# A change to a kernel

A Trainium2 kernel in Tile for eight cores. Each change is traced through the code before it is run; then its result is given, and at the end why.

## The inputs

From the reference program:

~~~python
kernel_name = 'mk_adaln_d1_jaxref_r8_b2a806'
~~~

The reference program's inputs, by name, type and shape, before any split over the cores:

~~~text
L0_attn_hidden_states: bfloat16 [2, 512, 512]
L0_attn_Wq: bfloat16 [512, 4096]
L0_attn_bq: bfloat16 [4096]
L0_attn_Wk: bfloat16 [512, 1024]
L0_attn_bk: bfloat16 [1024]
L0_attn_Wv: bfloat16 [512, 1024]
L0_attn_bv: bfloat16 [1024]
L0_attn_Wo: bfloat16 [4096, 512]
L0_attn_bo: bfloat16 [512]
L0_ffn_gate_w: bfloat16 [8, 512]
L0_ffn_base_w: bfloat16 [512, 512]
L0_ffn_base_b: bfloat16 [512]
L0_ffn_lora_A: bfloat16 [8, 16, 512]
L0_ffn_lora_B: bfloat16 [8, 512, 16]
L0_c: bfloat16 [2, 512]
L0_wmod: bfloat16 [512, 3072]
~~~

## The kernel

This version passes the check below.

~~~python
import contextlib
import numpy as np
import ml_dtypes
import concourse.bass as bass
import concourse.tile as tile
from concourse import mybir
from concourse.libnrt import (
    PhysicalAddress,
    get_dma_mask_from_physical,
    logical_to_physical_core_id,
)
BF = mybir.dt.bfloat16
F32 = mybir.dt.float32
ACTF = mybir.ActivationFunctionType
ALU = mybir.AluOpType
AX = mybir.AxisListType
ENG = mybir.EngineType
EPS = 1e-5
NH = 8
QS = 128.0 ** -0.5
BIG = 3.0e38
def input_shard_spec():
    hd = ("core_b", "hbm")
    return {
        "L0_attn_hidden_states": ("core_a", None, None),
        "L0_c": ("core_a", None),
        "L0_attn_Wq": (None, hd),
        "L0_attn_bq": (hd,),
        "L0_attn_Wk": (None, hd),
        "L0_attn_bk": (hd,),
        "L0_attn_Wv": (None, hd),
        "L0_attn_bv": (hd,),
        "L0_attn_Wo": (hd, None),
    }
def _tables():
    half = 64
    inv = 1.0 / 10000.0 ** (np.arange(half, dtype=np.float32) / half)
    ang = np.arange(512, dtype=np.float32)[None, :] * inv[:, None].astype(np.float32)
    c, s = np.cos(ang), np.sin(ang)
    bf = ml_dtypes.bfloat16
    ident = np.eye(128, dtype=np.float32)
    mask = np.where(np.arange(128)[None, :] <= np.arange(128)[:, None], 0.0, 1e30)
    cs = np.concatenate([np.concatenate([c, c]), np.concatenate([s, -s])], axis=1)
    mk = np.concatenate([np.zeros((128, 384)), mask], axis=1)
    return ident.astype(bf), cs.astype(bf), mk.astype(bf)
def kernel(tc, ins, outs):
    nc = tc.nc
    x, out = ins["L0_attn_hidden_states"], outs[0]
    ident_np, cs_np, mask_np = _tables()
    ident_d = nc.inline_tensor(ident_np, name="ident_d")
    cs_d = nc.inline_tensor(cs_np, name="cs_d")
    mask_d = nc.inline_tensor(mask_np, name="mask_d")
    with contextlib.ExitStack() as st:
        cst = st.enter_context(tc.sbuf_pool(name="cst", bufs=1))
        wk = st.enter_context(tc.sbuf_pool(name="wk", bufs=3))
        pw = st.enter_context(tc.sbuf_pool(name="pw", bufs=4))
        sm = st.enter_context(tc.sbuf_pool(name="sm", bufs=4))
        pss = st.enter_context(tc.psum_pool(name="pss", bufs=3))
        pst = st.enter_context(tc.psum_pool(name="pst", bufs=2))
        psa = st.enter_context(tc.psum_pool(name="psa", bufs=1))
        cpb = psa.tile([128, 512], F32, name="cpb")
        acc = [psa.tile([128, 2, 256], F32, name=f"acc{n}") for n in range(2)]
        def tp_half():
            return pst.tile([128, 512], BF, name="tp")
        pid = nc.sync.partition_id()
        xt = cst.tile([128, 4, 512], BF, name="xt")
        xi = x[0].rearrange("(i p) d -> p i d", p=128)
        c_rows = cst.tile([4, 128], BF, name="c_rows")
        ident = cst.tile([128, 128], BF, name="ident")
        wm1 = cst.tile([128, 2, 4, 2, 256], BF, name="wm1")
        cs = cst.tile([128, 1024], BF, name="cs")
        maskt = cst.tile([128, 512], BF, name="maskt")
        wkt = cst.tile([128, 4, 256], BF, name="wkt")
        wqt = cst.tile([128, 4, 1024], BF, name="wqt")
        wvt = cst.tile([128, 4, 256], BF, name="wvt")
        b_rows = cst.tile([20, 128], BF, name="b_rows")
        wmod_v = ins["L0_wmod"].rearrange("(k p) n -> p k n", p=128)
        wq_v = ins["L0_attn_Wq"].rearrange("(k p) n -> p k n", p=128)
        nc.sync.dma_start(out=xt[:, 0, :], in_=xi[:, 0])
        nc.scalar.dma_start(out=c_rows[:], in_=ins["L0_c"][0].rearrange("(k p) -> k p", p=128))
        nc.scalar.dma_start(out=ident[:], in_=ident_d[:, :])
        nc.sync.dma_start(out=xt[:, 1, :], in_=xi[:, 1])
        nc.sync.dma_start(out=xt[:, 2:4, :], in_=xi[:, 2:4])
        nc.scalar.dma_start(out=wm1[:, 0, :, 0], in_=wmod_v[:, :, 0:256])
        nc.scalar.dma_start(out=wm1[:, 0, :, 1], in_=wmod_v[:, :, 512:768])
        nc.sync.dma_start(out=wm1[:, 1, :, 0], in_=wmod_v[:, :, 256:512])
        nc.sync.dma_start(out=wm1[:, 1, :, 1], in_=wmod_v[:, :, 768:1024])
        nc.sync.dma_start(out=wkt[:], in_=ins["L0_attn_Wk"].rearrange("(k p) n -> p k n", p=128))
        nc.sync.dma_start(out=wqt[:, :, 0:256], in_=wq_v[:, :, 0:256])
        nc.sync.dma_start(out=cs[:], in_=cs_d[:, :])
        nc.sync.dma_start(out=wvt[:], in_=ins["L0_attn_Wv"].rearrange("(k p) n -> p k n", p=128))
        for name, lo, n in (("L0_attn_bq", 0, 8), ("L0_attn_bk", 8, 2), ("L0_attn_bv", 10, 2),
                            ("L0_attn_bo", 12, 4), ("L0_ffn_base_b", 16, 4)):
            nc.gpsimd.dma_start(out=b_rows[lo:lo + n, :], in_=ins[name].rearrange("(k p) -> k p", p=128))
        nc.gpsimd.dma_start(out=maskt[:], in_=mask_d[:, :])
        nc.sync.dma_start(out=wqt[:, :, 256:1024], in_=wq_v[:, :, 256:1024])
        wm2 = cst.tile([128, 4, 2048], BF, name="wm2")
        nc.sync.dma_start(out=wm2[:], in_=wmod_v[:, :, 1024:3072])
        wot = cst.tile([128, 8, 512], BF, name="wot")
        nc.sync.dma_start(out=wot[:], in_=ins["L0_attn_Wo"].rearrange("(h p) n -> p h n", p=128))
        bw = cst.tile([128, 4, 512], BF, name="bw")
        nc.sync.dma_start(out=bw[:], in_=ins["L0_ffn_base_w"].rearrange("(o p) d -> p o d", p=128))
        la = cst.tile([128, 512], BF, name="la")
        nc.sync.dma_start(out=la[:], in_=ins["L0_ffn_lora_A"].rearrange("e r d -> (e r) d"))
        gw = cst.tile([8, 512], BF, name="gw")
        nc.sync.dma_start(out=gw[:], in_=ins["L0_ffn_gate_w"][:, :])
        lb = cst.tile([128, 4, 8, 16], BF, name="lb")
        for o in range(4):
            nc.sync.dma_start(out=lb[:, o], in_=ins["L0_ffn_lora_B"].rearrange("e (o p) r -> p o e r", p=128)[:, o])
        xo = cst.tile([64, 2, 512], BF, name="xo")
        for g in range(2):
            nc.sync.dma_start(out=xo[:, g, :],
                              in_=x[0, bass.ds((pid % 4) * 64 + (256 if g == 0 else 0), 64), :])
        C, S = cs[:, 0:512], cs[:, 512:1024]
        epst = cst.tile([128, 1], F32, name="epst")
        nc.vector.memset(epst[:], EPS)
        oneb = cst.tile([128, 128], BF, name="oneb")
        nc.vector.memset(oneb[:], 1.0 / 512.0)
        nc.scalar.preload_act_table_set("natural_log_exp_and_others")
        tx = [cst.tile([128, 4, 4, 64], BF, name=f"tx{g}") for g in range(2)]
        rx = [cst.tile([128, 4, 4, 64], BF, name=f"rx{g}") for g in range(2)]
        ysend = [cst.tile([64, 512], BF, name=f"ysend{g}") for g in range(2)]
        yall = [cst.tile([64, 8, 512], BF, name=f"yall{g}") for g in range(2)]
        ms = tc.manual_schedule()
        ms.__enter__()
        mv = cst.tile([128, 4, 2], F32, name="mv")
        rs = cst.tile([128, 4], F32, name="rs")
        silT = cst.tile([128, 4], BF, name="silT")
        xn = cst.tile([128, 4, 512], BF, name="xn")
        hT = cst.tile([128, 4, 512], BF, name="hT")
        def stats(i):
            stt = sm.tile([128, 6], F32, name="stt")
            nc.vector.bn_stats(stt[:], xt[:, i, :])
            nc.vector.bn_aggr(mv[:, i, :], stt[:])
        def rstd(i):
            nc.scalar.activation(rs[:, i:i + 2], mv[:, i:i + 2, 1], ACTF.Ln, bias=epst[:])
            nc.scalar.activation(rs[:, i:i + 2], rs[:, i:i + 2], ACTF.Exp, scale=-0.5)
        def norm(i):
            nc.vector.tensor_scalar(xn[:, i, :], xt[:, i, :], mv[:, i, 0:1], rs[:, i:i + 1],
                                    ALU.subtract, ALU.mult)
        def warm(n):
            for _ in range(n):
                nc.tensor.matmul(cpb[:, 0:128], lhsT=oneb[:], rhs=oneb[:], start=True, stop=True)
        hps = [pss.tile([128, 2, 512], BF, name="ps") for _ in range(2)]
        def xtrans(i):
            for k in range(4):
                nc.tensor.transpose(hps[k % 2][:, k // 2, i * 128:(i + 1) * 128],
                                    xn[:, i, k * 128:(k + 1) * 128], ident[:])
        warm(30)
        cT = tp_half()
        nc.tensor.transpose(cT[:, 0:4], c_rows[:], ident[0:4, 0:4])
        warm(16)
        e_c = sm.tile([128, 4], F32, name="e_c")
        nmr = cst.tile([128, 1], F32, name="nmr")
        nc.scalar.activation(e_c[:], cT[:, 0:4], ACTF.Exp, scale=-1.0)
        stats(0)
        stats(1)
        rstd(0)
        stats(2)
        stats(3)
        rstd(2)
        nc.vector.tensor_scalar_add(e_c[:], e_c[:], 1.0)
        nc.vector.reciprocal(e_c[:], e_c[:])
        nc.vector.tensor_tensor(silT[:], cT[:, 0:4], e_c[:], ALU.mult)
        norm(0)
        nc.vector.scalar_tensor_tensor(nmr[:], mv[:, 2, 0:1], -1.0, rs[:, 2:3], ALU.mult, ALU.mult)
        nc.scalar.activation(xn[:, 2, :], xt[:, 2, :], ACTF.Identity, bias=nmr[:], scale=rs[:, 2:3])
        norm(1)
        norm(3)
        warm(8)
        sac = cst.tile([128, 2, 2, 2], F32, name="sac")
        mods = [pss.tile([128, 4], F32, name="ps"), pst.tile([128, 4], F32, name="tp")]
        def mod1(f):
            for j in range(4):
                for k in range(4):
                    nc.tensor.matmul(mods[f][:, j:j + 1],
                                     lhsT=wm1[:, f, k, j // 2, (j % 2) * 128:(j % 2 + 1) * 128],
                                     rhs=silT[:, k:k + 1], start=(k == 0), stop=(k == 3))
            nc.vector.tensor_copy(sac[:, f, 0], mods[f][:, 0:2])
            nc.vector.tensor_scalar_add(sac[:, f, 1], mods[f][:, 2:4], 1.0)
        def hT_dve(k):
            nc.vector.tensor_scalar(hT[:, k, :], hps[k % 2][:, k // 2, :], sac[:, k // 2, 1, k % 2:k % 2 + 1],
                                    sac[:, k // 2, 0, k % 2:k % 2 + 1], ALU.mult, ALU.add)
        def hT_act(k):
            nc.scalar.activation(hT[:, k, :], hps[k % 2][:, k // 2, :], ACTF.Identity,
                                 bias=sac[:, k // 2, 0, k % 2:k % 2 + 1], scale=sac[:, k // 2, 1, k % 2:k % 2 + 1])
        xtrans(0)
        mod1(0)
        xtrans(1)
        xtrans(3)
        xtrans(2)
        hT_dve(0)
        hT_act(1)
        mod1(1)
        hT_dve(2)
        hT_act(3)
        bp = tp_half()
        nc.tensor.transpose(bp[:, 0:20], b_rows[:], ident[0:20, 0:20])
        bT = cst.tile([128, 20], F32, name="bT")
        nc.vector.tensor_copy(bT[:], bp[:, 0:20])
        bqs = cst.tile([128, 8], F32, name="bqs")
        nc.vector.tensor_scalar_mul(bqs[:], bT[:, 0:8], -QS)
        region = [ms]
        def manual(*engines):
            if region:
                region.pop().__exit__(None, None, None)
            if engines:
                region.append(tc.manual_schedule(engines=set(engines)))
                region[0].__enter__()
        kr = cst.tile([128, 2, 512], BF, name="kr")
        qr = cst.tile([128, NH, 512], BF, name="qr")
        vt = cst.tile([128, 4, 2, 128], BF, name="vt")
        class Rope:
            def __init__(self, dst, ps, bias, scale):
                self.dst, self.ps, self.bias, self.scale = dst, ps, bias, scale
                self.tiles()
            def tiles(self, pool=None):
                self.qb, self.t1, self.t2 = [(pool or wk).tile([128, 512], BF, name=n + "0" * bool(pool))
                                             for n in ("qb", "t1", "t2")]
            def evac(self):
                nc.scalar.activation(self.qb[:], self.ps, ACTF.Identity, bias=self.bias, scale=self.scale)
            def cos(self, e, c=slice(0, 512)):
                e.tensor_tensor(self.t1[:, c], self.qb[:, c], C[:, c], ALU.mult)
            def sin(self, c=slice(0, 512)):
                for d, o in (slice(0, 64), slice(64, 128)), (slice(64, 128), slice(0, 64)):
                    nc.vector.tensor_tensor(self.t2[d, c], self.qb[o, c], S[o, c], ALU.mult)
            def add(self, e, c=slice(0, 512)):
                e.tensor_tensor(self.dst[:, c], self.t1[:, c], self.t2[:, c], ALU.add)
            def steps(self, fast=False):
                def first():
                    self.evac()
                    self.cos(nc.gpsimd)
                def second():
                    self.sin()
                    self.add(nc.vector if fast else nc.gpsimd)
                return [first, second]
        def proj(wt, col, pool):
            ps = pool.tile([128, 512], F32, name="ps" if pool is pss else "tp")
            for k in range(4):
                nc.tensor.matmul(ps[:], lhsT=wt[:, k, col:col + 128], rhs=hT[:, k, :],
                                 start=(k == 0), stop=(k == 3))
            return ps
        def proj_k(g, pool=pss):
            ps = proj(wkt, g * 128, pool)
            return Rope(kr[:, g, :], ps[:], bT[:, 8 + g:9 + g], 1.0)
        def proj_q(h, pool=pss):
            ps = proj(wqt, h * 128, pool)
            return Rope(qr[:, h, :], ps[:], bqs[:, h:h + 1], -QS)
        def proj_v(i2, pool=pss):
            ps = pool.tile([128, 512], F32, name="ps" if pool is pss else "tp")
            for i in (2 * i2, 2 * i2 + 1):
                for k in range(4):
                    nc.tensor.matmul(ps[:, (i % 2) * 256:(i % 2 + 1) * 256],
                                     lhsT=hT[:, k, i * 128:(i + 1) * 128], rhs=wvt[:, k, :],
                                     start=(k == 0), stop=(k == 3))
            def evac():
                nc.scalar.copy(vt[:, 2 * i2:2 * i2 + 2, :, :], ps[:].rearrange("p (i g n) -> p i g n", i=2, g=2))
            return [evac]
        mdx = cst.tile([128, 16], F32, name="mdx")
        gabo = cst.tile([128, 4], F32, name="gabo")
        gbb = cst.tile([128, 4], F32, name="gbb")
        bwT = cst.tile([128, 4, 512], BF, name="bwT")
        lgT = cst.tile([128, 4, 136], BF, name="lgT")
        lbT = cst.tile([128, 512], BF, name="lbT")
        gbv = cst.tile([128, 4], F32, name="gbv")
        cbs = cst.tile([128, 4, 33], BF, name="cbs")
        nc.gpsimd.memset(cbs[:], 0.0)
        one1 = cst.tile([33, 128], BF, name="one1")
        nc.gpsimd.memset(one1[:], 1.0)
        rowb = cst.tile([33, 512], BF, name="rowb")
        rowg = cst.tile([33, 136], BF, name="rowg")
        ga2 = cst.tile([64, 136], F32, name="ga2")
        mp = cpb[:, 272:288]
        def mod2_mm(part):
            for j in range(part * 4, part * 4 + 4):
                for k in range(4):
                    nc.tensor.matmul(mp[:, j:j + 1], lhsT=wm2[:, k, j * 128:(j + 1) * 128],
                                     rhs=silT[:, k:k + 1], start=(k == 0), stop=(k == 3))
        m2 = cst.tile([128, 16], F32, name="m2")
        gbd = cst.tile([128, 4, 128], BF, name="gbd")
        sg = cst.tile([128, 16], F32, name="sg")
        ab = cst.tile([128, 16], F32, name="ab")
        def mod2(part):
            e = nc.vector
            if part == 0:
                e.tensor_copy(m2[:], mp)
            if part == 1:
                e.tensor_scalar(sg[:], m2[:], 0.0, 0.5, ALU.is_ge, ALU.subtract)
            if part == 2:
                e.tensor_tensor(ab[:], sg[:], m2[:], ALU.mult)
                e.tensor_scalar(ab[:], ab[:], 0.125, 4.0, ALU.max, ALU.mult)
            if part == 3:
                e.tensor_tensor(mdx[:], ab[:], sg[:], ALU.mult)
            if part in (4, 5):
                for o in (2 * part - 8, 2 * part - 7):
                    e.tensor_scalar_mul(gbd[:, o, :], ident[:], mdx[:, 12 + o:13 + o])
            if part == 6:
                e = nc.gpsimd
                e.tensor_tensor(gabo[:], mdx[:, 0:4], bT[:, 12:16], ALU.mult)
                e.tensor_tensor(gbb[:], mdx[:, 12:16], bT[:, 16:20], ALU.mult)
                e.tensor_copy(mdx[:, 4:8], m2[:, 4:8])
                e.tensor_scalar_add(mdx[:, 8:12], m2[:, 8:12], 1.0)
                e.tensor_copy(cbs[:, :, 0], mdx[:, 8:12])
                e.tensor_copy(cbs[:, :, 32], mdx[:, 4:8])
        later = []
        def const_bw(k, copy):
            tp = pst.tile([128, 512], F32, name="tp")
            for o in range(4):
                nc.tensor.matmul(tp[:, o * 128:(o + 1) * 128], lhsT=bw[:, o, k * 128:(k + 1) * 128],
                                 rhs=gbd[:, o, :], start=(o == 0), stop=(o == 3))
            later.append(lambda: copy(bwT[:, k, :], tp[:]))
        def const_lora():
            tp = pst.tile([128, 544], BF, name="tp")
            for k in range(4):
                nc.tensor.transpose(tp[:, k * 128:(k + 1) * 128], la[:, k * 128:(k + 1) * 128], ident[:])
                nc.tensor.transpose(tp[:, 512 + k * 8:520 + k * 8], gw[:, k * 128:(k + 1) * 128], ident[0:8, 0:8])
            def rest():
                nc.vector.tensor_copy(lgT[:, :, 0:128], tp[:, 0:512].rearrange("p (k e) -> p k e", k=4))
                nc.vector.tensor_copy(lgT[:, :, 128:136], tp[:, 512:544].rearrange("p (k e) -> p k e", k=4))
            later.append(rest)
        def const_lb():
            tp = pst.tile([128, 512], F32, name="tp")
            for o in range(4):
                nc.tensor.matmul(tp[:, o * 128:(o + 1) * 128], lhsT=lb[:, o].rearrange("p e r -> p (e r)"),
                                 rhs=gbd[:, o, :], start=(o == 0), stop=(o == 3))
            later.append(lambda: nc.scalar.mul(lbT[:], tp[:], 2.0))
        def const_rowg():
            tp = pst.tile([128, 136], F32, name="tp")
            for k in range(4):
                nc.tensor.matmul(tp[0:33, :], lhsT=cbs[:, k, :], rhs=lgT[:, k, :], start=(k == 0), stop=(k == 3))
            later.append(lambda: nc.vector.tensor_copy(rowg[:], tp[0:33, :]))
        def const_rowb():
            tp = pst.tile([128, 512], F32, name="tp")
            for k in range(4):
                nc.tensor.matmul(tp[0:33, :], lhsT=cbs[:, k, :], rhs=bwT[:, k, :], start=(k == 0), stop=(k == 3))
            later.append(lambda: nc.vector.tensor_copy(rowb[:], tp[0:33, :]))
        def const_rep():
            tp = pst.tile([128, 144], F32, name="tp")
            nc.tensor.matmul(tp[0:64, 0:136], lhsT=one1[32:33, 0:64], rhs=rowg[32:33, :], start=True, stop=True)
            for o in range(4):
                nc.tensor.matmul(tp[:, 136 + o:137 + o], lhsT=rowb[32:33, o * 128:(o + 1) * 128],
                                 rhs=one1[32:33, 0:1], start=True, stop=True)
            def rest():
                nc.vector.tensor_copy(ga2[:], tp[0:64, 0:136])
                nc.vector.tensor_tensor(gbv[:], tp[:, 136:140], gbb[:], ALU.add)
            later.append(rest)
        class Unit:
            def __init__(self, h, tiles, grp):
                self.h, self.tiles, self.grp = h, tiles, grp
            def scores(self):
                h, g = self.h, self.h // 4
                n = len(self.tiles)
                self.off = [0] * n
                for a in range(1, n):
                    self.off[a] = self.off[a - 1] + (self.tiles[a - 1] + 1) * 128
                self.tot = self.off[-1] + (self.tiles[-1] + 1) * 128
                self.nm = sm.tile([128, 2], F32, name="nm")
                self.sl = sm.tile([128, 2], F32, name="sl")
                self.pr = pw.tile([128, 512], BF, name="pr")
                self.sp = pss.tile([128, 512], F32, name="ps")
                for a, i in enumerate(self.tiles):
                    L = (i + 1) * 128
                    nc.tensor.matmul(self.sp[:, self.off[a]:self.off[a] + L],
                                     lhsT=qr[:, h, i * 128:(i + 1) * 128], rhs=kr[:, g, 0:L],
                                     start=True, stop=True)
            def rowmax(self, a):
                L = (self.tiles[a] + 1) * 128
                s = self.sp[:, self.off[a]:self.off[a] + L]
                nc.vector.tensor_tensor_reduce(s, s, maskt[:, 512 - L:512], 1.0, BIG, ALU.add, ALU.min,
                                               self.nm[:, a:a + 1])
            def exp(self):
                for a, i in enumerate(self.tiles):
                    p = slice(self.off[a], self.off[a] + (i + 1) * 128)
                    nc.scalar.activation(self.pr[:, p], self.sp[:, p], ACTF.Exp, scale=-1.0,
                                         bias=self.nm[:, a:a + 1], accum_out=self.sl[:, a:a + 1])
            def recip(self):
                n = len(self.tiles)
                nc.vector.reciprocal(self.sl[:, 0:n], self.sl[:, 0:n])
            def norm(self):
                for a, i in enumerate(self.tiles):
                    p = self.pr[:, self.off[a]:self.off[a] + (i + 1) * 128]
                    if i == 0:
                        nc.gpsimd.tensor_tensor(p, p, self.sl[:, a:a + 1].broadcast_to([128, (i + 1) * 128]), ALU.mult)
                    else:
                        nc.vector.tensor_scalar_mul(p, p, self.sl[:, a:a + 1])
            def transp_mm(self):
                self.tp = pst.tile([128, 512], BF, name="tp")
                self.pt = pw.tile([128, 512], BF, name="pt")
                at = [0, 1, 2, 3] if len(self.tiles) == 1 else [1, 2, 0]
                for j in range(self.tot // 128):
                    nc.tensor.transpose(self.tp[:, at[j] * 128:(at[j] + 1) * 128],
                                        self.pr[:, j * 128:(j + 1) * 128], ident[:])
            def transp_evac(self, act=False):
                copy = nc.scalar.copy if act else nc.vector.tensor_copy
                copy(self.pt[:, 0:self.tot], self.tp[:, 0:self.tot])
            def pv(self, extra=False):
                h, g = self.h, self.h // 4
                self.cp = cpb[:, 0:256] if not extra else pss.tile([128, 256], F32, name="ps")[:]
                if len(self.tiles) == 1:
                    i = self.tiles[0]
                    for j in range(i + 1):
                        nc.tensor.matmul(self.cp[:, (i % 2) * 128:(i % 2 + 1) * 128], lhsT=vt[:, j, g, :],
                                         rhs=self.pt[:, j * 128:(j + 1) * 128], start=(j == 0), stop=(j == i))
                else:
                    nc.tensor.matmul(self.cp, lhsT=vt[:, 0, g, :], rhs=self.pt[:, 0:256], start=True, stop=False)
                    nc.tensor.matmul(self.cp[:, 128:256], lhsT=vt[:, 1, g, :], rhs=self.pt[:, 256:384],
                                     start=False, stop=True)
        ctx = {}
        def ctx_evac(u):
            g = u.h // 4
            c = wk.tile([128, 256], BF, name="ctx")
            nc.scalar.activation(c[:], u.cp, ACTF.Identity, bias=bT[:, 10 + g:11 + g])
            ctx[u.h] = c
        def wo(h):
            for n in (2, 3, 0, 1) if h == NH - 1 else range(4):
                nc.tensor.matmul(acc[n // 2][:, n % 2, :], lhsT=wot[:, h, n * 128:(n + 1) * 128], rhs=ctx[h][:],
                                 start=(h == 0 and n % 2 == 0), stop=(h == NH - 1 and n % 2 == 1))
        def acc_evac(g):
            for n in range(4):
                src = acc[n // 2][:, n % 2, :].rearrange("p (j t) -> p j t", j=4)
                if n < 2:
                    nc.scalar.activation(tx[g][:, :, n, :], src, ACTF.Copy, scale=mdx[:, n:n + 1])
                else:
                    nc.vector.tensor_scalar_mul(tx[g][:, :, n, :], src, mdx[:, n:n + 1])
        with tc.collective(replica_groups=[list(range(8))], sems=5,
                           shared_outs=[r[:] for r in rx] + [y[:] for y in yall]) as cc:
            def arms():
                for arm in tc.SwitchCoreId([ENG.Pool]):
                    chip = arm.logical - arm.logical % 8
                    yield arm, arm.logical % 8, [
                        logical_to_physical_core_id(chip + r, arm.node_id_4) for r in range(8)]
            def dst_of(arm, phys, ap, sem):
                pa = PhysicalAddress.from_phys(phys, node_id=arm.node_id_4)
                return bass.Dst(ap, rid=pa.rid, pnc=pa.pnc, write_sem=sem.sem)
            def exchange(g):
                for arm, me, phys in arms():
                    b, s = me // 4, me % 4
                    cc.remote_dma_fused([
                        bass.RemoteDMATransfer(
                            dma_engine_mask=0xF << (4 * (s ^ j)), src=tx[g][:, j],
                            dst=dst_of(arm, phys[4 * b + j], rx[g][:, s], cc.sems[g]))
                        for j in range(4)])
                cc.wait_inc(cc.sems[g], 16, acquire=[rx[g][:]])
            def y_sem(g, me):
                return cc.sems[2 + g + (me >= 4 and g)]
            def send_y(g):
                for arm, me, phys in arms():
                    if me:
                        cc.remote_dma_fused([bass.RemoteDMATransfer(
                            dma_engine_mask=get_dma_mask_from_physical(phys[me], phys[0]), src=ysend[g][:],
                            dst=dst_of(arm, phys[0], yall[g][:, me], y_sem(g, me)))])
            def wait_y(g, ranks=range(1, 8)):
                for arm, me, phys in arms():
                    if not me:
                        cc.wait_inc(y_sem(g, ranks[0]), sum(
                            get_dma_mask_from_physical(phys[r], phys[0]).bit_count() for r in ranks),
                            acquire=[yall[g][:, ranks[0]:ranks[-1] + 1]])
            def chain(g):
                xp = [pst.tile([128, 2, 64], F32, name="tp") for _ in range(2)]
                for k in range(4):
                    nc.tensor.matmul(xp[k // 2][:, k % 2, :], lhsT=xo[:, g, k * 128:(k + 1) * 128],
                                     rhs=ident[0:64, 0:64], start=(k % 2 == 0), stop=False)
                for f in range(2):
                    for s in range(4):
                        nc.tensor.matmul(xp[f][:].rearrange("p k t -> p (k t)"), lhsT=ident[:],
                                         rhs=rx[g][:, s, 2 * f:2 * f + 2].rearrange("p k t -> p (k t)"),
                                         start=False, stop=(s == 3))
                def bck(ap, n=4):
                    return ap.rearrange("p (k o) -> p k o", o=1).broadcast_to([128, n, 64])
                x1 = sm.tile([128, 4, 64], BF, name="x1")
                for f in range(2):
                    nc.vector.tensor_tensor(x1[:, 2 * f:2 * f + 2], xp[f][:], bck(gabo[:, 2 * f:2 * f + 2], 2), ALU.add)
                sq = sm.tile([128, 4, 64], BF, name="sq")
                for f in range(2):
                    h = slice(2 * f, 2 * f + 2)
                    nc.vector.tensor_tensor(sq[:, h], x1[:, h], x1[:, h], ALU.mult)
                x1s = sm.tile([128, 4, 64], BF, name="x1s")
                nc.gpsimd.tensor_tensor(x1s[:], x1[:], bck(mdx[:, 8:12]), ALU.mult)
                x1c = sm.tile([128, 4, 64], BF, name="x1c")
                nc.gpsimd.tensor_tensor(x1c[:], x1[:], bck(gbv[:]), ALU.add)
                yield
                stp = pst.tile([64, 1], F32, name="tp")
                for k in range(4):
                    nc.tensor.matmul(stp[:], lhsT=x1[:, k, :], rhs=oneb[:, 0:1], start=(k == 0), stop=(k == 3))
                sqp = pst.tile([64, 128], F32, name="tp")
                for k in range(4):
                    nc.tensor.matmul(sqp[0:1, 64:128], lhsT=oneb[:, 0:1], rhs=x1[:, k, :],
                                     start=(k == 0), stop=(k == 3))
                for k in range(4):
                    nc.tensor.matmul(sqp[:, 0:1], lhsT=sq[:, k, :], rhs=oneb[:, 0:1], start=(k == 0), stop=(k == 3))
                nm = sm.tile([64, 1], F32, name="nm_")
                nc.vector.tensor_scalar_mul(nm[:], stp[:], -1.0)
                epm = sm.tile([64, 1], F32, name="epm")
                nc.vector.tensor_scalar(epm[:], stp[:], nm[:], EPS, ALU.mult, ALU.add)
                nmr_ = sm.tile([1, 64], BF, name="nmr_")
                nc.vector.tensor_scalar_mul(nmr_[:], sqp[0:1, 64:128], -1.0)
                rstd = sm.tile([64, 1], F32, name="rstd")
                nc.scalar.activation(rstd[:], sqp[:, 0:1], ACTF.Ln, bias=epm[:])
                nc.scalar.activation(rstd[:], rstd[:], ACTF.Exp, scale=-0.5)
                yield
                gp = pss.tile([128, 136], F32, name="ps")
                for k in range(4):
                    nc.tensor.matmul(gp[0:64, :], lhsT=x1s[:, k, :], rhs=lgT[:, k, :], start=(k == 0), stop=False)
                nc.tensor.matmul(gp[0:64, :], lhsT=nmr_[:], rhs=rowg[0:1, :], start=False, stop=True)
                rp = pss.tile([64, 512], F32, name="ps")
                for k in range(4):
                    nc.tensor.matmul(rp[:, k * 128:(k + 1) * 128], lhsT=x1c[:, k, :], rhs=ident[:],
                                     start=(k == 0), stop=(k == 3))
                rr = sm.tile([64, 512], F32, name="rr")
                nc.scalar.copy(rr[:], rp[:])
                yb = pss.tile([64, 512], F32, name="ps")
                yield
                for k in range(4):
                    nc.tensor.matmul(yb[:], lhsT=x1s[:, k, :], rhs=bwT[:, k, :], start=(k == 0), stop=False)
                nc.tensor.matmul(yb[:], lhsT=nmr_[:], rhs=rowb[0:1, :], start=False, stop=True)
                lg = sm.tile([64, 8], F32, name="lg")
                nc.vector.scalar_tensor_tensor(lg[:], gp[0:64, 128:136], rstd[:], ga2[:, 128:136], ALU.mult, ALU.add)
                low = sm.tile([64, 128], F32, name="low")
                nc.vector.scalar_tensor_tensor(low[:], gp[0:64, 0:128], rstd[:], ga2[:, 0:128], ALU.mult, ALU.add)
                m8 = sm.tile([64, 8], F32, name="m8")
                nc.vector.max(m8[:], lg[:])
                nm1 = sm.tile([64, 1], F32, name="nm1")
                nc.vector.tensor_scalar_mul(nm1[:], m8[:, 0:1], -1.0)
                ex = sm.tile([64, 8], F32, name="ex")
                nc.scalar.activation(ex[:], lg[:], ACTF.Exp, bias=nm1[:])
                def bcr(ap):
                    return ap.rearrange("p (e o) -> p e o", o=1).broadcast_to([64, 8, 16])
                ml = sm.tile([64, 8, 16], F32, name="ml")
                nc.vector.scalar_tensor_tensor(ml[:], bcr(lg[:]), m8[:, 1:2], low[:].rearrange("p (e r) -> p e r", e=8),
                                               ALU.is_ge, ALU.mult)
                lw = sm.tile([64, 8, 16], BF, name="lw")
                nc.vector.tensor_tensor(lw[:], ml[:], bcr(ex[:]), ALU.mult)
                yield
                tp = tp_half()
                nc.tensor.transpose(tp[:, 0:64], lw[:].rearrange("p e r -> p (e r)"), ident[0:64, 0:64])
                lwT = sm.tile([128, 64], BF, name="lwT")
                nc.scalar.copy(lwT[:], tp[:, 0:64])
                wg = sm.tile([64, 8], F32, name="wg")
                ws = sm.tile([64, 1], F32, name="ws")
                nc.vector.scalar_tensor_tensor(wg[:], lg[:], m8[:, 1:2], ex[:], ALU.is_ge, ALU.mult, accum_out=ws[:])
                rb = sm.tile([64, 512], F32, name="rb")
                if g:
                    nc.vector.scalar_tensor_tensor(rb[:], yb[:], rstd[:], rr[:], ALU.mult, ALU.add)
                else:
                    yr = sm.tile([64, 512], F32, name="yr")
                    nc.scalar.mul(yr[:], yb[:], rstd[:])
                nc.vector.reciprocal(ws[:], ws[:])
                yield
                yl = pss.tile([64, 512], F32, name="ps")
                nc.tensor.matmul(yl[:], lhsT=lwT[:], rhs=lbT[:], start=True, stop=True)
                if g:
                    nc.vector.scalar_tensor_tensor(ysend[g][:], yl[:], ws[:], rb[:], ALU.mult, ALU.add)
                else:
                    ys = sm.tile([64, 512], F32, name="ys")
                    nc.scalar.mul(ys[:], yl[:], ws[:])
                    nc.gpsimd.tensor_tensor(rb[:], yr[:], rr[:], ALU.add)
                    nc.gpsimd.tensor_tensor(ysend[g][:], ys[:], rb[:], ALU.add)
                send_y(g)
            adds = []
            def flush():
                for f in list(adds):
                    f.pop(0)()
                    if not f:
                        adds.remove(f)
            ua = [Unit(h, [i], 0) for h in range(NH) for i in (3, 2)]
            ub = [Unit(h, [1, 0], 1) for h in range(NH)]
            units = ua + ub
            NU = len(units)
            ua = [Unit(h, [i], 0) for h in range(NH) for i in (3, 2)]
            ub = [Unit(h, [1, 0], 1) for h in range(NH)]
            units = ua + ub
            NU = len(units)
            lo, hi = slice(0, 256), slice(256, 512)
            k0 = proj_k(0)
            k0.evac()
            k0.cos(nc.vector)
            k0.sin()
            q0 = proj_q(0)
            q0.tiles(cst)
            q0.evac()
            q0.cos(nc.vector, hi)
            k0.add(nc.vector)
            q0.sin(hi)
            q1 = proj_q(1)
            q1.evac()
            q1.cos(nc.gpsimd)
            q0.add(nc.vector, hi)
            v0 = proj_v(0, pst)
            units[0].scores()
            q1.sin()
            q1.add(nc.gpsimd)
            v0[0]()
            def q0_low():
                q0.cos(nc.gpsimd, lo)
                q0.sin(lo)
                q0.add(nc.gpsimd, lo)
            def consts(t):
                if t == 9:
                    const_lora()
                if 13 <= t < 17:
                    const_bw(t - 13, nc.vector.tensor_copy if t % 2 else nc.scalar.copy)
                if t == 17:
                    const_lb()
                if t == 18:
                    const_rowg()
                if t == 20:
                    const_rowb()
                if t == 22:
                    const_rep()
            def last_of_head(t):
                return 0 <= t < NU and units[t].tiles[0] != 3
            def pv(t, extra=False):
                if 0 <= t < NU:
                    units[t].pv(extra)
                    if last_of_head(t):
                        ctx_evac(units[t])
            def wo_of(t):
                if last_of_head(t):
                    u = units[t]
                    wo(u.h)
                    if u.h == NH - 1:
                        acc_evac(u.grp)
                        exchange(u.grp)
            def loop(t):
                if t + 1 < NU:
                    units[t + 1].scores()
                pv(t - 4)
                if 2 <= t:
                    units[t - 2].transp_mm()
                if t in (1, 3):
                    adds.append(proj_v(1, pst) if t == 1 else proj_k(1, pst).steps())
                if t % 2 == 0 and t // 2 + 2 < NH:
                    adds.append(proj_q(t // 2 + 2, pss if t else pst).steps(t == 10))
                if t == 13:
                    adds.append([q0_low])
                olds = later[:]
                del later[:]
                units[t].rowmax(0)
                if 1 <= t:
                    units[t - 1].recip()
                if len(units[t].tiles) == 2:
                    units[t].rowmax(1)
                units[t].exp()
                for f in olds:
                    f()
                if 1 <= t:
                    units[t - 1].norm()
                if 2 <= t:
                    units[t - 2].transp_evac(units[t - 2].tiles == ([2] if t < 10 else [3]))
                flush()
                wo_of(t - 5)
                consts(t)
                for part in {4: (0,), 5: (1, 2), 6: (3,)}.get(t, ()):
                    mod2_mm(part)
                if 6 <= t < 13:
                    later.append(lambda: mod2(t - 6))
            for t in range(NU):
                loop(t)
            ch = [chain(0), chain(1)]
            def pv_evac(u, extra=False):
                units[u].pv(extra)
                ctx_evac(units[u])
            pv_evac(20)
            units[23].recip()
            for f in later:
                f()
            units[23].norm()
            units[22].transp_mm()
            units[22].transp_evac()
            pv_evac(21, True)
            wo_of(19)
            units[23].transp_mm()
            units[23].transp_evac()
            pv_evac(22)
            wo_of(20)
            pv_evac(23, True)
            wo_of(21)
            wo_of(22)
            next(ch[0])
            wo_of(23)
            next(ch[0])
            next(ch[0])
            next(ch[0])
            next(ch[0])
            next(ch[1])
            next(ch[0], None)
            next(ch[1])
            wait_y(0)
            for _ in ch[1]:
                pass
            wait_y(1, range(1, 4))
            wait_y(1, range(4, 8))
        manual()
        ov = out.rearrange("b (g s p) d -> g p b s d", g=2, p=64)
        for arm in tc.SwitchCoreId([ENG.SP, ENG.Activation]):
            if arm.logical % 8 == 0:
                for g in range(2):
                    o = ov[1 - g]
                    nc.sync.dma_start(out=o[:, 0, 0], in_=ysend[g][:])
                    (nc.scalar if g else nc.sync).dma_start(out=o[:, 0, 1:4], in_=yall[g][:, 1:4])
                    nc.sync.dma_start(out=o[:, 1], in_=yall[g][:, 4:8])
~~~

## The check

Each version is built for the chip and then run in the instruction-level simulator with its race detector on. The run must end, and the outputs must be finite and agree with the reference within bounds. A version can fail by a data race, a semaphore race, a deadlock, NaN or inf, wrong values, a read of memory that it has not written, or a refusal by the build. The simulator fills memory that was never written with NaN and refuses most reads of bytes that still belong to an earlier tile. Tile gives a tile its slot at its first write; tiles of one tag take their slots in the order in which the code first writes them, while other ready work may be reordered; a deadlock over slots is found when the kernel is built.

## Change 1, to the kernel above

~~~diff
--- before.py
+++ after.py
@@ -465,6 +465,7 @@
                         nc.tensor.matmul(xp[f][:].rearrange("p k t -> p (k t)"), lhsT=ident[:],
                                          rhs=rx[g][:, s, 2 * f:2 * f + 2].rearrange("p k t -> p (k t)"),
                                          start=False, stop=(s == 3))
+                yield
                 def bck(ap, n=4):
                     return ap.rearrange("p (k o) -> p k o", o=1).broadcast_to([128, n, 64])
                 x1 = sm.tile([128, 4, 64], BF, name="x1")
@@ -501,15 +502,18 @@
                 gp = pss.tile([128, 136], F32, name="ps")
                 for k in range(4):
                     nc.tensor.matmul(gp[0:64, :], lhsT=x1s[:, k, :], rhs=lgT[:, k, :], start=(k == 0), stop=False)
-                nc.tensor.matmul(gp[0:64, :], lhsT=nmr_[:], rhs=rowg[0:1, :], start=False, stop=True)
                 rp = pss.tile([64, 512], F32, name="ps")
-                for k in range(4):
-                    nc.tensor.matmul(rp[:, k * 128:(k + 1) * 128], lhsT=x1c[:, k, :], rhs=ident[:],
-                                     start=(k == 0), stop=(k == 3))
+                def center():
+                    nc.tensor.matmul(gp[0:64, :], lhsT=nmr_[:], rhs=rowg[0:1, :], start=False, stop=True)
+                def residual():
+                    for k in range(4):
+                        nc.tensor.matmul(rp[:, k * 128:(k + 1) * 128], lhsT=x1c[:, k, :], rhs=ident[:],
+                                         start=(k == 0), stop=(k == 3))
+                for f in (center, residual) if g else (residual, center):
+                    f()
                 rr = sm.tile([64, 512], F32, name="rr")
                 nc.scalar.copy(rr[:], rp[:])
                 yb = pss.tile([64, 512], F32, name="ps")
-                yield
                 for k in range(4):
                     nc.tensor.matmul(yb[:], lhsT=x1s[:, k, :], rhs=bwT[:, k, :], start=(k == 0), stop=False)
                 nc.tensor.matmul(yb[:], lhsT=nmr_[:], rhs=rowb[0:1, :], start=False, stop=True)
@@ -539,12 +543,12 @@
                 ws = sm.tile([64, 1], F32, name="ws")
                 nc.vector.scalar_tensor_tensor(wg[:], lg[:], m8[:, 1:2], ex[:], ALU.is_ge, ALU.mult, accum_out=ws[:])
                 rb = sm.tile([64, 512], F32, name="rb")
+                if g == 0:
+                    nc.vector.reciprocal(ws[:], ws[:])
+                    yield
+                nc.vector.scalar_tensor_tensor(rb[:], yb[:], rstd[:], rr[:], ALU.mult, ALU.add)
                 if g:
-                    nc.vector.scalar_tensor_tensor(rb[:], yb[:], rstd[:], rr[:], ALU.mult, ALU.add)
-                else:
-                    yr = sm.tile([64, 512], F32, name="yr")
-                    nc.scalar.mul(yr[:], yb[:], rstd[:])
-                nc.vector.reciprocal(ws[:], ws[:])
+                    nc.vector.reciprocal(ws[:], ws[:])
                 yield
                 yl = pss.tile([64, 512], F32, name="ps")
                 nc.tensor.matmul(yl[:], lhsT=lwT[:], rhs=lbT[:], start=True, stop=True)
@@ -553,7 +557,7 @@
                 else:
                     ys = sm.tile([64, 512], F32, name="ys")
                     nc.scalar.mul(ys[:], yl[:], ws[:])
-                    nc.gpsimd.tensor_tensor(rb[:], yr[:], rr[:], ALU.add)
+                    yield
                     nc.gpsimd.tensor_tensor(ysend[g][:], ys[:], rb[:], ALU.add)
                 send_y(g)
             adds = []
@@ -660,6 +664,8 @@
             def pv_evac(u, extra=False):
                 units[u].pv(extra)
                 ctx_evac(units[u])
+            A, B = ch
+            next(A)
             pv_evac(20)
             units[23].recip()
             for f in later:
@@ -668,6 +674,7 @@
             units[22].transp_mm()
             units[22].transp_evac()
             pv_evac(21, True)
+            next(A)
             wo_of(19)
             units[23].transp_mm()
             units[23].transp_evac()
@@ -676,17 +683,19 @@
             pv_evac(23, True)
             wo_of(21)
             wo_of(22)
-            next(ch[0])
             wo_of(23)
-            next(ch[0])
-            next(ch[0])
-            next(ch[0])
-            next(ch[0])
-            next(ch[1])
-            next(ch[0], None)
-            next(ch[1])
+            next(A)
+            next(A)
+            next(B)
+            next(B)
+            next(A)
+            next(B)
+            next(A)
+            next(A)
+            next(B)
+            next(A, None)
             wait_y(0)
-            for _ in ch[1]:
+            for _ in B:
                 pass
             wait_y(1, range(1, 4))
             wait_y(1, range(4, 8))
~~~

### Trace

1. The diff, hunk by hunk.
 - Hunk 1: a `yield` after the `rx` matmuls of `chain`, so the matmuls into the two `xp` tiles (pool `pst`, tag `tp`) end a segment, and the readers (`x1`) begin the next one.
 - Hunk 2: `gp`/`rp` (pool `pss`) matmul order depends on `g`; the `yield` before the `yb` matmuls goes.
 - Hunk 3: `rb` is formed on the Vector engine for both g; `yr` goes; for g 0 there is a `yield` before `rb`.
 - Hunk 4: for g 0, a `yield` before the last Pool add; the `yr`+`rr` Pool add goes.
 - Hunks 5 to 7: `A, B = ch`; `next(A)` before `pv_evac(20)`; `next(A)` after `pv_evac(21, True)`; a new interleaving after `wo_of(23)`.

2. Segments, recounted. For A (g 0):
 - S0: `xp` matmuls.
 - S1: `x1`, `sq`, `x1s`, `x1c`.
 - S2: `stp`, `sqp`, `rstd`.
 - S3: `gp`, `rp`, `yb`, up to `lw`.
 - S4: transpose of `lw`, `ws`.
 - S4b: `rb`.
 - S5: `yl`, `ys`.
 - S5b: the add and `send_y`.

 For B (g 1): S0, S1, S2, S3, S4 with `rb`, S5 with the send. The tail calls A eight times: two early, then six, the last as `next(A, None)`. B is called four times and `for _ in B` finishes it. The counts agree, and `send_y(0)` is reached before `wait_y(0)`.

3. Does A's S0 read `rx[0]` before its data is requested? `exchange(0)` comes from `wo_of(15)`, since unit 15 is head 7 with tiles [2], and `wo_of(t - 5)` gives 15 at t = 20. The loop runs to t = 23, so `cc.wait_inc(... acquire=[rx[g][:]])` precedes the new `next(A)`. B's S0 comes after `wo_of(23)`, which issues `exchange(1)`. This closes.

4. New operands. `rb` for g 0 has in0 `yb` in PSUM, scalar `rstd` and in1 `rr` in SBUF: one PSUM tensor input, which the Trainium skill's PSUM page allows for the Vector engine. `rr` was written in S3 by `nc.scalar.copy(rr[:], rp[:])`. The remaining Pool add reads `ys` and `rb`, both SBUF tiles. Starting `gp` and finishing it with `center` after `residual` touches `rp` in between, a different tile and so a different bank; its start flag cannot clear `gp`'s bits. These close.

5. `pss` slots (bufs=3) in the tail. A's S3 takes `gp`, `rp`, `yb`. Their readers are `lg`/`low` (S3), `rr` (S3) and `rb` (S4b). `yl` in S5 takes a freed slot and is read by `ys` in the same segment. B's S3 comes after A's S5, so three slots come free by instructions already issued. The extra `pv` tiles of units 21 and 23 are read by `ctx_evac` directly after. This closes.

6. `pst` slots (bufs=2). All tiles of this pool carry the tag `tp`: `xp = [pst.tile([128, 2, 64], F32, name="tp") for _ in range(2)]`, and `self.tp = pst.tile([128, 512], BF, name="tp")` in `transp_mm`. State after t = 23: unit 21's `tp` was transposed and evacuated in loop 23 (`units[t - 2]`); `const_rep`'s tile from t = 22 was emptied by `olds` in loop 23. Nothing new is allocated by `consts(23)`. Both slots are thus free, or become free through instructions already issued, when the tail starts.

7. The first trip of the tail, in code order.
 - `next(A)`: the k = 0 matmul first writes `xp[0]` (one slot), and k = 2 first writes `xp[1]` (the other slot). The segment ends at the new `yield`; no reader of either tile has been issued.
 - `pv_evac(20)`: uses `cpb` and the `ctx` tile, no `tp`.
 - `units[23].recip()`, the `later` list, `units[23].norm()`: no new `tp`.
 - `units[22].transp_mm()`: first write of a third `tp` tile, while both slots are held.

8. Who frees a slot? Each `xp` tile's last accesses are `nc.vector.tensor_tensor(x1[:, 2 * f:2 * f + 2], xp[f][:], ...)` for f = 0 and 1, in S1. S1 is issued by the second `next(A)`, which stands after `units[22].transp_mm()`, `units[22].transp_evac()` and `pv_evac(21, True)`. Both `x1` adds are on the Vector engine.

9. Can the Vector engine reach the `x1` adds without the transposes? Ahead of them stands `units[22].transp_evac()`, with `act=False`, hence `nc.vector.tensor_copy(self.pt..., self.tp...)`. It reads the third tile, so it waits on the TensorE transposes; those wait for an `xp` slot; that slot waits for the `x1` add, behind the copy in code order on the same engine. Ring: transposes of unit 22 → release of `xp` → `x1` add → evacuation copy → transposes of unit 22.

10. Could a reordering break the ring by lifting the `x1` adds above the copy? `ms = tc.manual_schedule()` with no engine named is entered before the compute section, and `region = [ms]` is only left by the `manual()` after the collective block. The tail lies inside it, so the order written is the order kept on each engine. Nor can unit 22's tile be written before `xp[1]`: tiles of one tag are first written in code order. The ring stands.

11. The prior order for comparison: S0 and S1 were one segment issued after units 22 and 23 had been transposed and evacuated, so the `x1` adds followed their matmuls directly and no third `tp` was wanted in between. The new `yield` together with the early `next(A)` makes the difference.

12. The later `tp` users: unit 23's transposes, A's S2 (`stp`, `sqp`), B's S0 then S1, A's S4, B's S2 and B's S4 each read their tiles before the next ones are needed. No second ring appears there.

13. Weighing. The operands, the `pss` slots and the semaphore counts hold. The one fault is the slot ring of steps 7 to 10; it depends on no timing, only on two `tp` slots and the written order. It should be met when the kernel is built, as a deadlock over the `tp` slots. The remaining doubt is whether the manual region lets the Vector engine run `x1` early.

Verdict before the run: it deadlocks (chance of passing: 6 in 100).

### Result

The version deadlocked.

~~~text
concourse.bass_interp.DeadlockException: Deadlock detected!
Tile tp_1715 (needed by I-1717, InstMatmult from kernel.py::391) is waiting for a slot of tag 'tp' (without tag= or offset=, a tile's tag is its name) of pool 'pst' (bufs=2); all of that tag's slots are held by tp_1694, tp_1695.
If the tiles on a line above must be live at the same time, raise bufs= for their tag or give some of them another tag.
Core 0, ins I-1718, InstMatmult from kernel.py::391 deadlocked waiting for instruction I-1717, InstMatmult from kernel.py::391 to start in instruction I-1718
Core 0, ins I-1719, InstMatmult from kernel.py::391 deadlocked waiting for instruction I-1717, InstMatmult from kernel.py::391 to start in instruction I-1719
Core 0, ins I-1720, InstTensorCopy from kernel.py::395 deadlocked waiting for instruction I-1717, InstMatmult from kernel.py::391 to complete in instruction I-1720
Core 0, ins I-1720, InstTensorCopy from kernel.py::395 deadlocked waiting for instruction I-1719, InstMatmult from kernel.py::391 to complete in instruction I-1720
Core 0, ins I-1722, InstMatmult from kernel.py::405 deadlocked waiting for instruction I-1719, InstMatmult from kernel.py::391 to start in instruction I-1722
Core 0, ins I-1723, InstMatmult from kernel.py::406 deadlocked waiting for instruction I-1722, InstMatmult from kernel.py::405 to start in instruction I-1723
Core 0, ins I-1725, InstActivation from kernel.py::412 deadlocked waiting for instruction I-1723, InstMatmult from kernel.py::406 to complete in instruction I-1725
Core 0, ins I-1725, InstActivation from kernel.py::412 deadlocked waiting for instruction I-1722, InstMa
~~~

## Trying a fix

Steps 7 to 10 found it. tp_1715 is unit 22's transpose tile, first written by I-1717 (line 391); tp_1694 and tp_1695 are A's two xp tiles, holding both slots. I-1720 is the evacuation ahead of x1. The second next(A) must precede units[22].transp_mm().

~~~diff
--- before.py
+++ after.py
@@ -672,8 +672,8 @@
                 f()
             units[23].norm()
+            next(A)
             units[22].transp_mm()
             units[22].transp_evac()
             pv_evac(21, True)
-            next(A)
             wo_of(19)
             units[23].transp_mm()
~~~

Both x1 adds now stand ahead of unit 22's transposes and copy, so each xp slot is freed by work already issued. The adds wait for rx[0], whose sends left every core at t = 20, so no cross-core ring forms. A still gets eight calls. Recounting later tp and ps tiles finds each read before its slot is wanted. The remaining risk is an unseen fault in the new interleaving that the deadlock hid. Chance of passing: 88 in 100.

The patched version passed the check.

The run confirms that the slot ring is gone and shows no second fault; the patched version was not run on a chip. The patch cures the fault. Unit 22's transposes and evacuation copy now stand behind the `x1` adds. Their wait for `rx[0]` is not new: in change 1 the `rx` matmuls of the first `next(A)` already stood ahead of these transposes on TensorE. "The second next(A) must precede units[22].transp_mm()" is too strong: with the first `next(A)` moved to just before the second, the `xp` tiles would be written later, also without a ring.

## Why change 1 failed

A slot of a tag returns only when the last use of its tile has run, so a first write beyond `bufs` needs a release that does not itself wait for that write, directly or through the order on an engine. Here the release stood behind the writer's own consumer, the evacuation copy. The two slots come from the `pst` pool's `bufs=2`, the order from the manual region. Before the change, writes and reads of `xp` in one segment protected these lines.

On a chip. The build stops while the instructions are being ordered, so no program exists and nothing reaches a chip.

The trace in hindsight. The forecast was right. Steps 7 to 10 decided it, and they hold. The first result settles the doubt left in step 13, whether the manual region lets the adds run early: they did not. Step 10 rested partly on how `manual_schedule` keeps order, which the printed code does not define. The `pss` count of step 5 and the later `tp` users of step 12 were not tested by the first run, since the build stopped before; the patched version passed with both as the trace counted them.

To carry over. When a generator's `yield` is moved between the writes and the reads of pool tiles, count the slots of that tag still held at every later first write before the readers are issued, and check whether any of those readers sits, in the order kept on its engine, behind that first write or behind work that waits for it. A manually ordered region keeps the order as written on each engine that it orders.
